# A change to a kernel

A Trainium2 kernel in raw Bass. Each change is traced through the code before it is run; then its result is given, and at the end why.

## The inputs

From the reference program:

~~~python
kernel_name = 'mk_adj_preln_d1_adj_r2_c5be2c'
_drawn_inputs = setup_inputs
def setup_inputs(seed: int=0):
    np.random.seed(seed)
    _w = jnp.asarray
    def _rec_inputs():
        import jax
        import jax.numpy as jnp
        _gk = jax.random.key(seed)
        x = -0.0005146 + 1 * jax.random.normal(jax.random.fold_in(_gk, 1), (8, 1024, 128), jnp.float32)
        _w = (1.0 + jnp.arange(1024, dtype=jnp.float32)) ** (-0.5)
        _w = _w / _w.mean()
        _pij = jnp.clip(0.015625 * _w[:, None] * _w[None, :], 0.0, 1.0)
        _a = jax.random.uniform(jax.random.fold_in(_gk, 2), (8, 1024, 1024)) < _pij
        adj = _a.astype(jnp.int32)
        return (x, adj)
    x, adj = _rec_inputs()
    def _L0_gnn_setup():
        import jax, jax.numpy as jnp
        import numpy as np
        B, N, C, OUT, S = (4, 1024, 128, 128, 25)
        DENSITY = 0.008
        key = jax.random.key(seed)
        kA, kX, kW = jax.random.split(key, 3)
        A = jax.random.bernoulli(kA, DENSITY, (B, N, N)).astype(jnp.int32)
        X = jax.random.normal(kX, (B, N, C), dtype=jnp.float32)
        W = jax.random.normal(kW, (2 * C, OUT), dtype=jnp.float32) * np.float32(1.0 / np.sqrt(2 * C))
        b = jnp.zeros((OUT,), dtype=jnp.float32)
        return {'A': A, 'X': X, 'W': W, 'b': b}
    _L0_gnn_all = _L0_gnn_setup()
    _L0_gnn_in = {k: v for k, v in _L0_gnn_all.items() if k in ('W', 'b')}
    del _L0_gnn_all
    return {'x': x, 'adj': adj, 'L0_gnn_W': _L0_gnn_in['W'], 'L0_gnn_b': _L0_gnn_in['b']}
def setup_inputs(seed=0):
    import zlib
    import numpy as np
    out = dict(_drawn_inputs(seed))
    spreads = {'L0_gnn_b': (0.0, 0.1)}
    factors = {}
    for name, (base, spread) in spreads.items():
        noise = np.random.default_rng([zlib.crc32(name.encode()), seed]).standard_normal(out[name].shape)
        drawn = base * np.exp(spread * noise) if base else spread * noise
        out[name] = jnp.asarray(drawn.astype(out[name].dtype))
    for name, factor in factors.items():
        out[name] = (out[name] * factor).astype(out[name].dtype)
    return out
~~~

## The kernel

This version passes the check below. Parts that the changes do not touch are left out, as marked.

~~~python
from contextlib import ExitStack
import concourse.bass as bass
from concourse import mybir
F32 = mybir.dt.float32
F16 = mybir.dt.float16
BF16 = mybir.dt.bfloat16
I32 = mybir.dt.int32
U32 = mybir.dt.uint32
ALU = mybir.AluOpType
ACT = mybir.ActivationFunctionType
AX = mybir.AxisListType
P = 128
NEIGHBOURS = 25
BASE = 4
EPS = 1e-5
SCALE = 4096.0
BIG = 128.0
def build(nc, x, adj, W, b, out):
    B, N, C = x.shape
    K = N // P
    ROWS = 512
    Q = ROWS // P
    GROUPS = B * N // ROWS
    PER_BATCH = N // ROWS
    UNROLL = 2 * PER_BATCH
    ITERS = GROUPS // UNROLL
    PAIRS = K // 2
# ... lines 28 to 33 stand in the diff
    SELECT_WITH, RANK_WITH = spread_over(7, 14), spread_over(6, 13)
    LATE_EARLY, LATE_WITH, COUNT_WITH, COUNT_USE, LATE_HOT_USES = 4, {4: (4, 5), 5: (6, 7)}, (6, 7), 8, (13, 14)
    LATE_USES, HIGH_USE, TURN_USE = {14: (0, 1), 15: (2, 3)}, 10, 15
    STATS_USES, MOMENTS_USE, GAIN_USE = (9, 10), 12, 5
    CHAINS, LINK = 4, 2
    SKEWS = 16 * (2 * CHAINS - 1)
    RING = 2 * K
    FIRST_RING = K + LATE_EARLY
    REST_AT, RANK_AT, LATE_AT = -LATE_EARLY, K - LATE_EARLY, 2 * K - LATE_EARLY
    TURNED = 16 * Q
# ... lines 44 to 52 stand in the diff
    kept_by_class = kept.rearrange("(p k) r -> p k r", k=K)
    with ExitStack() as ctx:
        def sb(name, shape, dt):
            return ctx.enter_context(nc.sbuf_tensor(name, shape, dt))
        def psum(name, shape, dt):
            return ctx.enter_context(nc.psum_tensor(name, shape, dt))
        def sem(name):
            return ctx.enter_context(nc.semaphore(name))
        ones = sb("ones", [P, P], BF16)
        eye = sb("eye", [P, P], BF16)
        eye32 = sb("eye32", [P, P], F32)
        upto = sb("upto", [P, P], BF16)
# ... lines 65 to 72 stand in the diff
        late_bias_i = sb("late_bias_i", [P, K], I32)
        bias_late = sb("bias_late", [P, 1], F32)
        bias_cut = sb("bias_cut", [P, 1], F32)
        bias_eps = sb("bias_eps", [P, 1], F32)
        bias_in = sb("bias_in", [3, C], F32)
        bias_part = sb("bias_part", [3, 3, C], BF16)
        bias_rest = sb("bias_rest", [3, 2, C], F32)
        bias_sum = sb("bias_sum", [3, 3, C], BF16)
        bias_parts = sb("bias_parts", [3, Q * C], BF16)
        w_in = sb("w_in", [P, 2, C], F32)
        w_scaled = sb("w_scaled", [P, 2, C], F32)
        adj_in = sb("adj_in", [P, 2, Q * N], I32)
        mask = sb("mask", [P, Q, N], BF16)
        mask_t = sb("mask_t", [P, K, ROWS], BF16)
        chosen = sb("chosen", [P, K, ROWS], BF16)
        picks = sb("picks", [P, K, ROWS], BF16)
        rank = sb("rank", [P, 2, K, ROWS], BF16)
# ... lines 90 to 99 stand in the diff
        stats = sb("stats", [P, K, 6], F32)
        moments = sb("moments", [P, K, 2], F32)
        held = sb("held", [P, 4], F32)
        spread = sb("spread", [P, K], F32)
        gain = sb("gain", [P, K], F32)
        h32 = sb("h32", [P, K, C], F32)
        h_hi = sb("h_hi", [P, 2, K, C], F16)
        h_lo = sb("h_lo", [P, 2, K, C], F16)
        hi_skew = sb("hi_skew", [P, 2, K, C], F16)
        lo_skew = sb("lo_skew", [P, 2, K, C], F16)
        h_t = sb("h_t", [P, 2, PER_BATCH, Q, P], F32)
        best = sb("best", [P, 2, 2, 2, ROWS], F32)
        agg_t = sb("agg_t", [P, ROWS], F32)
        xres = sb("xres", [P, 2, Q * C], F32)
        second_chosen = late_hot[:, :, :].bitcast(BF16)
        picked = [psum(f"picked{s}", [P, 2, ROWS], F32) for s in range(2)]
        ring = [psum(f"ring{s}", [P, ROWS], F32) for s in range(2)]
        side = psum("side", [P, ROWS], F32)
        final = psum("final", [P, ROWS], F32)
        turned_bank = [picked[n // 2][:, n % 2, :].bitcast(BF16).rearrange("p (k r) -> p k r", k=2) for n in range(PAIRS)]
        adj_first = [sem(f"adj_first{q}") for q in range(Q)]
        adj_loaded = [sem(f"adj_loaded{s}") for s in range(2)]
        xres_loaded = [sem(f"xres_loaded{s}") for s in range(2)]
        stored = [sem(f"stored{s}") for s in range(2)]
# ... lines 124 to 126 left out
        basics_made = sem("basics_made")
# ... lines 128 to 134 left out
        place_written = sem("place_written")
        chosen_made = sem("chosen_made")
        chosen_stored = sem("chosen_stored")
        picks_loaded = sem("picks_loaded")
        first_stored = [sem(f"first_stored{i}") for i in range(2)]
        first_loaded = sem("first_loaded")
        ring_read = sem("ring_read")
        first_ranked = sem("first_ranked")
        late_clamped = sem("late_clamped")
        late_made = sem("late_made")
        late_skewed = sem("late_skewed")
        h_skewed = sem("h_skewed")
        count_written = sem("count_written")
# ... lines 148 to 153 stand in the diff
        picked_copied = sem("picked_copied")
        picked_read = sem("picked_read")
        late_hot_made = [sem(f"late_hot_made{s}") for s in range(2)]
        late_written = [sem(f"late_written{s}") for s in range(2)]
        late_read = [sem(f"late_read{s}") for s in range(2)]
        fold_step = sem("fold_step")
        agg_made = sem("agg_made")
        final_written = sem("final_written")
        result_made = sem("result_made")
        stats_made = sem("stats_made")
        moments_made = sem("moments_made")
        spread_made = sem("spread_made")
        gain_made = sem("gain_made")
# ... lines 167 to 172 left out
        h_turned = sem("h_turned")
        block = ctx.enter_context(nc.Block())
        def over_groups(eng, step):
            with eng.Fori(0, ITERS - 1) as it:
                for u in range(UNROLL):
                    step(it, u)
            for u in range(UNROLL):
                step(ITERS - 1, u)
        def g_of(it, u):
            return it * UNROLL + u
        def batch_of(it, u):
            return it * (UNROLL // PER_BATCH) + u // PER_BATCH
        def at_end(it, u, ahead):
            return isinstance(it, int) and it * UNROLL + u + ahead >= GROUPS
        def ring_of(it, u):
            return (it * UNROLL + u) * RING + FIRST_RING
# ... lines 189 to 197 stand in the diff
                for r in range(CHAINS):
                    turn = LINK * r
                    sp.dma_start(dst[r::CHAINS, turn:K, :], src[r::CHAINS, 0:K - turn, :]).then_inc(signal, 16)
                    if r:
                        sp.dma_start(dst[r::CHAINS, 0:turn, :], src[r::CHAINS, K - turn:K, :]).then_inc(signal, 16)
            def skew_late(g):
                sp.wait_ge(late_made, PAIRS * (g + 1))
                skew(late_skew, late, late_skewed)
            def skew_h(batch, slot):
                sp.wait_ge(h_made, batch + 1)
                skew(hi_skew[:, slot], h_hi[:, slot], h_skewed)
                sp.wait_ge(lo_made, batch + 1)
                skew(lo_skew[:, slot], h_lo[:, slot], h_skewed)
            masks_due = sp.alloc_register("sp_masks_due")
            sp.reg_mov(masks_due, 0)
            def turn_masks():
                sp.reg_add(masks_due, masks_due, Q)
                for q in range(Q):
# ... lines 216 to 219 left out
            chosen_due = sp.alloc_register("sp_chosen_due")
            stored_due = sp.alloc_register("sp_stored_due")
            picks_due = sp.alloc_register("sp_picks_due")
            for due in (chosen_due, stored_due, picks_due):
                sp.reg_mov(due, 0)
            def store_chosen(first):
                for k in range(K):
                    sp.reg_add(chosen_due, chosen_due, 1)
                    if k == 0 and not first:
                        sp.wait_ge(picks_loaded, picks_due)
                    sp.wait_ge(chosen_made, chosen_due)
                    sp.dma_start(kept_by_block[k], (second_chosen if first else chosen)[:, k, :]).then_inc(chosen_stored, 16)
            def first_picks(i):
                part = slice(i * (P // 2), (i + 1) * (P // 2))
                sp.wait_ge(first_stored[i], 16 * HALF)
                sp.dma_start(picks[part, :, :], kept_by_class[part]).then_inc(first_loaded, 16)
            def load_picks(ranked):
                sp.reg_add(stored_due, stored_due, LANDED)
                sp.reg_add(picks_due, picks_due, 16)
                if ranked is not None:
                    sp.wait_ge(ring_read, ranked)
# ... lines 241 to 247 stand in the diff
                sp.dma_start(bias_in[i:i + 1, :], b.rearrange("(a n) -> a n", a=1)).then_inc(weights_loaded, 16)
            sp.reg_mov(masks_due, 3 * Q)
            sp.reg_mov(chosen_due, K)
            load_adj(1, 1)
            sp.wait_ge(mask_made, Q)
            load_adj(2, 0)
            for i in range(2):
                first_picks(i)
            sp.wait_ge(normed_made, 1)
            load_x(1)
            for q in range(Q):
                sp.wait_ge(mask_made, 2 * Q + q + 1)
                sp.dma_start_transpose(mask_t[:, :, q * P:(q + 1) * P], mask[:, q, :]).then_inc(mask_turned, 16)
# ... lines 261 to 268 left out
            def step(it, u):
                g = g_of(it, u)
                if not at_end(it, u, 4):
                    load_adj(g + 4, u % 2)
                if not at_end(it, u, 2):
                    store_chosen(False)
                    load_picks(ring_of(it, u) + RANK_AT + K)
                if u % PER_BATCH == PER_BATCH - 1 and not at_end(it, u, PER_BATCH + 1):
                    sp.wait_ge(normed_made, batch_of(it, u + 1) + 1)
                    load_x(batch_of(it, u + 1) + 1)
                if not at_end(it, u, 1):
                    skew_late(g + 1)
                if not at_end(it, u, 3):
                    turn_masks()
# ... lines 283 to 289 stand in the diff
            over_groups(sp, step)
        @block.gpsimd
# ... lines 292 to 298 stand in the diff
            nc.gpsimd.memset(bias_eps[:, :], EPS).then_inc(basics_made, 1)
            nc.gpsimd.memset(bias_late[:, :], -(BASE + 0.5)).then_inc(basics_made, 1)
            pool.wait_ge(basics_made, 8)
            line = dict(pattern=[[1, P]], channel_multiplier=-1, fill=0.0)
            nc.gpsimd.affine_select(out=eye[:, :], in_=ones[:, :], compare_op=ALU.is_equal, base=0, **line).then_inc(basics_made, 1)
            nc.gpsimd.affine_select(out=upto[:, :], in_=ones[:, :], compare_op=ALU.is_ge, base=0, **line).then_inc(basics_made, 1)
            nc.gpsimd.affine_select(out=eye32[:, :], in_=eye32[:, :], compare_op=ALU.is_equal, base=0, **line).then_inc(basics_made, 1)
            def low_part(batch, slot):
                pool.wait_ge(h_made, batch + 1)
                nc.gpsimd.tensor_tensor(h_lo[:, slot, :, :], h32[:, :, :], h_hi[:, slot, :, :], ALU.subtract).then_inc(lo_made, 1)
            scaled_due = pool.alloc_register("pool_scaled_due")
            pool.reg_mov(scaled_due, 0)
            def normalize(batch):
                pool.reg_add(scaled_due, scaled_due, 1)
                pool.wait_ge(gain_made, 2 * batch + 2)
                if isinstance(batch, int) and batch == 0:
                    pool.wait_ge(mask_made, Q)
                mean = moments[:, :, 0:1].to_broadcast([P, K, C])
                nc.gpsimd.tensor_tensor(h32[:, :, :], x_in[:, :, :], mean, ALU.subtract).then_inc(centred, 1)
                pool.wait_ge(centred, batch + 1)
                scale = gain[:, :].unsqueeze(2).to_broadcast([P, K, C])
                nc.gpsimd.tensor_tensor(h32[:, :, :], h32[:, :, :], scale, ALU.mult).then_inc(scaled, 1)
                pool.wait_ge(scaled, 1)
                pool.wait_ge(scaled, scaled_due)
                nc.gpsimd.tensor_scalar(h32[:, :, :], h32[:, :, :], 0.0, None, ALU.max).then_inc(normed_made, 1)
            most_due = pool.alloc_register("pool_most_due")
            others_due = pool.alloc_register("pool_others_due")
            normed_due = pool.alloc_register("pool_normed_due")
# ... lines 327 to 332 stand in the diff
                if normed:
                    pool.reg_add(normed_due, normed_due, 1)
                pool.wait_ge(late_reduced, 1)
                pool.wait_ge(late_reduced, most_due)
# ... lines 337 to 351 stand in the diff
                more = not at_end(it, u, 1)
                if more and u % PER_BATCH == PER_BATCH - 1:
                    normalize(batch_of(it, u + 1))
                fold_count(u % 2 if more else 0, u % 2)
                if more:
                    if u % PER_BATCH == PER_BATCH - 1:
                        low_part(batch_of(it, u + 1), ((u + 1) // PER_BATCH) % 2)
            over_groups(pool, step)
        @block.scalar
        def _(act):
            act.wait_ge(consts_made, 3)
            def await_masks(slot):
                act.reg_add(turned_due, turned_due, TURNED)
                act.reg_add(adj_due[slot], adj_due[slot], 16)
                act.wait_ge(mask_turned, TURNED)
                act.wait_ge(mask_turned, turned_due)
                act.wait_ge(adj_loaded[slot], adj_due[slot])
            def make_masks(slot, quarters):
                if 0 in quarters:
                    await_masks(slot)
                for q in quarters:
                    counts = adj_in[:, slot, q * N:(q + 1) * N].bitcast(U32)
                    nc.scalar.activation(mask[:, q, :], counts, ACT.Sign).then_inc(mask_made, 1)
            def stage(at, k, dst, bias):
                act.wait_ge(ring_written, at + k + 1)
                nc.scalar.activation(dst[:, k, :], ring[k % 2][:, :], ACT.Relu, bias=bias).then_inc(ring_read, 1)
            def choose(g, k):
                second = isinstance(g, int) and g == 1
                if k == 0 and not (isinstance(g, int) and g < 2):
                    act.wait_ge(chosen_stored, LANDED * (g - 1))
                act.wait_ge(place_written, g * K + k + 1)
                nc.scalar.activation((second_chosen if second else chosen)[:, k, :], side[:, :], ACT.Sign, bias=bias_cut[:, 0:1], scale=-1.0).then_inc(chosen_made, 1)
            def find_late(p, s, ranked):
                act.wait_ge(ring_read, ranked)
                nc.scalar.activation(late[:, 2 * p:2 * p + 2, :], rank[:, s, 2 * p:2 * p + 2, :], ACT.Sign,
                                     bias=bias_late[:, 0:1]).then_inc(late_made, 1)
            def spreads(batch):
# ... lines 389 to 399 stand in the diff
            turned_due = act.alloc_register("act_turned_due")
            adj_due = [act.alloc_register(f"act_adj_due{s}") for s in range(2)]
            act.reg_mov(turned_due, 0)
            for due in adj_due:
                act.reg_mov(due, 16)
            for n in range(2):
                act.wait_ge(block_turned, n + 1)
                nc.scalar.copy(mask_t[:, 2 * n:2 * n + 2, :], turned_bank[n]).then_inc(block_copied[0], 1)
            for k in range(K):
                choose(0, k)
                if k == 1:
                    spreads(0)
# ... lines 412 to 423 left out
            for k in range(LATE_EARLY):
                stage(K, k, late_rank, late_bias[:, k:k + 1])
            def step(it, u):
# ... lines 427 to 429 left out
                new_batch = more and u % PER_BATCH == PER_BATCH - 1
                batch, slot = batch_of(it, u + 1), ((u + 1) // PER_BATCH) % 2
                for use in range(PAIRS, USES):
                    for k in LATE_WITH.get(use, ()):
                        stage(at + REST_AT, k, late_rank, late_bias[:, k:k + 1])
# ... lines 435 to 440 left out
                    if use == TURN_USE and u % PER_BATCH == 0:
                        turned_h(batch_of(it, u), (u // PER_BATCH) % 2)
                if not at_end(it, u, 3):
                    make_masks((u + 1) % 2, range(Q))
                if u % PER_BATCH == 0 and not at_end(it, u, PER_BATCH):
                    spreads(batch_of(it, u) + 1)
                if more:
# ... lines 448 to 450 left out
                    for k in range(LATE_EARLY):
                        stage(at + LATE_AT, k, late_rank, late_bias[:, k:k + 1])
            over_groups(act, step)
        @block.tensor
        def _(pe):
# ... lines 456 to 458 left out
            def accumulate(at, k, terms):
                take(at + k)
                for i, (w, m) in enumerate(terms):
                    last = nc.tensor.matmul(ring[k % 2][:, :], w[:, :], m, start=(i == 0), stop=(i == len(terms) - 1))
                last.then_inc(ring_written, 1)
            def turn_blocks(g, q):
                pe.wait_ge(mask_made, Q * g + q + 1)
# ... lines 466 to 468 left out
                for k in range(K):
                    last = nc.tensor.transpose(turned_bank[k // 2][:, k % 2, q * P:(q + 1) * P], mask[:, q, k * P:(k + 1) * P], eye[:, :])
                    if q == Q - 1 and k % 2:
                        last.then_inc(block_turned, 1)
# ... lines 473 to 492 left out
            def late_ranks(g, at, k):
# ... lines 494 to 496 left out
                if k % LINK:
                    terms.append((half_ones, late_skew[:, k - 1, :]))
                accumulate(at, k, terms)
            def count(g, i):
                if i == 0:
                    pe.wait_ge(result_made, g + 1)
                for c in range(CHAINS):
                    last = nc.tensor.matmul(final[c * PART:(c + 1) * PART, :], half_ones[:, 0:PART], late_skew[:, LINK * c + i, :],
                                            start=(i == 0), stop=(i == LINK - 1), skip_group_check=True)
                if i == LINK - 1:
                    last.then_inc(count_written, 1)
            def turn_h(batch, chosen, counted):
                pe.wait_ge(normed_made, batch + 1)
                for n, bank in enumerate((side, final)):
                    if n == 0:
                        pe.wait_ge(chosen_made, chosen)
                    else:
                        pe.wait_ge(late_reduced, counted)
                    for j in range(4):
                        last = nc.tensor.transpose(bank[:, j * P:(j + 1) * P], h32[:, 4 * n + j, :], eye32[:, :])
                    last.then_inc(h_written, 1)
            def pick(dst, hi, lo, k, onehot, slot, start, stop):
                nc.tensor.matmul(dst, hi[:, slot, k, :], onehot, start=start, stop=False)
                return nc.tensor.matmul(dst, lo[:, slot, k, :], onehot, start=False, stop=stop)
            def pick_pair(g, use, slot):
# ... lines 522 to 528 left out
                for j in range(2):
                    last = pick(picked[p % 2][:, j, :], h_hi, h_lo, 2 * p + j, hot[:, t % 3, 2 * p + j, :], slot, True, True)
                last.then_inc(picked_written, 1)
            def project(g, it, u):
                slot = (u // PER_BATCH) % 2
                pe.wait_ge(result_made, g + 1)
                if u % PER_BATCH == 0:
                    pe.wait_ge(h_turned, 2 * batch_of(it, u) + 2)
                pe.wait_ge(late_reduced, g + 1)
                part = u % PER_BATCH
                nc.tensor.matmul(final[:, :], ones[0:3, :], bias_parts[:, :], start=True, stop=False)
                for q in range(Q):
                    nc.tensor.matmul(final[:, q * C:(q + 1) * C], h_t[:, slot, part, q, :], w_scaled[:, 0, :],
                                     start=False, stop=False)
                pe.wait_ge(agg_made, g + 1)
                for q in range(Q):
# ... lines 545 to 551 stand in the diff
                    pe.wait_ge(late_read[s], done + r + 1)
# ... lines 553 to 559 stand in the diff
            known_due = pe.alloc_register("pe_known_due")
            pe.reg_mov(known_due, 0)
            pe.wait_ge(basics_made, 11)
            pe.wait_ge(consts_made, 6)
            for q in range(Q):
                turn_blocks(0, q)
            for k in range(K):
                place(0, k)
            for q in range(Q):
                turn_blocks(1, q)
            pe.wait_ge(chosen_made, K)
            for k in range(3):
                place(1, k)
# ... lines 573 to 586 left out
            def step(it, u):
# ... lines 588 to 590 left out
                slot = (u // PER_BATCH) % 2
                next_slot = ((u + 1) // PER_BATCH) % 2
                new_batch = more and u % PER_BATCH == PER_BATCH - 1
                done = pe.snap(rounds_done)
                for use in range(PAIRS, USES):
                    if use == USES - 1 and u % PER_BATCH == 0:
                        pe.wait_ge(h_skewed, 2 * SKEWS * (batch_of(it, u) + 1))
                    pick_pair(g, use, slot)
                    for k in LATE_WITH.get(use, ()):
                        late_ranks(g, at + REST_AT, k)
                    if use in COUNT_WITH:
                        count(g, COUNT_WITH.index(use))
                    for k in RANK_WITH[use] if more else []:
                        ranks(g + 1, at + RANK_AT, k)
                    for k in SELECT_WITH[use] if not at_end(it, u, 2) else []:
# ... lines 606 to 621 stand in the diff
                        pe.wait_ge(lo_made, batch_of(it, u + 1) + 1)
                    for use in (0, 1):
                        pe.wait_ge(late_read[use], done + 1)
                        pick_pair(g + 1, use, next_slot)
                if more:
                    late_ranks(g + 1, at + LATE_AT, 0)
                    late_ranks(g + 1, at + LATE_AT, 1)
                    pick_pair(g + 1, 2, next_slot)
                    late_ranks(g + 1, at + LATE_AT, 2)
                    pick_pair(g + 1, 3, next_slot)
                    late_ranks(g + 1, at + LATE_AT, 3)
                project(g, it, u)
            over_groups(pe, step)
        @block.vector
        def _(dve):
            def first_mask(q):
                dve.wait_ge(adj_first[q], 16)
                nc.vector.tensor_scalar(mask[:, q, :], adj_in[:, 0, q * N:(q + 1) * N], 0.0, None, ALU.not_equal).then_inc(mask_made, 1)
            def next_mask(g, q):
                dve.wait_ge(block_turned, PAIRS * g)
                dve.wait_ge(adj_loaded[g % 2], 16)
                nc.vector.tensor_scalar(mask[:, q, :], adj_in[:, g % 2, q * N:(q + 1) * N], 0.0, None, ALU.not_equal).then_inc(mask_made, 1)
            def high_part(batch, slot):
                dve.wait_ge(normed_made, batch + 1)
                nc.vector.tensor_copy(h_hi[:, slot, :, :], h32[:, :, :]).then_inc(h_made, 1)
            def first_low():
                dve.wait_ge(h_made, 1)
                nc.vector.tensor_tensor(h_lo[:, 0, :, :], h32[:, :, :], h_hi[:, 0, :, :], ALU.subtract).then_inc(lo_made, 1)
# ... lines 650 to 652 left out
                    nc.vector.bn_stats(stats[:, k, :], x_in[:, k, :]).then_inc(stats_made, 1)
            def moments_of(batch):
                dve.wait_ge(stats_made, K * (batch + 1))
                nc.vector.memset(held[:, 3:4], 0.0)
                for k in range(K):
                    nc.vector.bn_aggr(moments[:, k, :], stats[:, k, :]).then_inc(moments_made, 1)
            def make_gain(batch):
                dve.wait_ge(spread_made, batch + 1)
                nc.vector.reciprocal(gain[:, :], spread[:, :]).then_inc(gain_made, 1)
                dve.wait_ge(gain_made, 2 * batch + 1)
                nc.vector.tensor_scalar(gain[:, :], gain[:, :], SCALE, None, ALU.mult).then_inc(gain_made, 1)
            def make_hot(t, s):
                nc.vector.tensor_scalar(hot[:, (t - 1) % 3, :, :], rank[:, s, :, :], float(t), None,
# ... lines 666 to 672 stand in the diff
                    dve.wait_ge(picked_copied, 2 * g + s + 1)
# ... lines 674 to 686 stand in the diff
                dve.wait_ge(xres_loaded[s], loaded)
                nc.vector.scalar_tensor_tensor(out=xres[:, s, :], in0=final[:, :], scalar=0.0, in1=xres[:, s, :],
                                               op0=ALU.max, op1=ALU.add).then_inc(result_made, 1)
            rounds_done = dve.alloc_register("dve_rounds_done")
            dve.reg_mov(rounds_done, 0)
            for i, opened in enumerate((result_made, late_read[0], late_read[1])):
                nc.vector.memset(held[:, i:i + 1], 0.0).then_inc(opened, 1)
            dve.wait_ge(basics_made, 11)
            nc.vector.tensor_copy(numbers[:, :], numbers_i[:, :]).then_inc(consts_made, 1)
            nc.vector.scalar_tensor_tensor(out=rank_w[:, :], in0=eye[:, :], scalar=BIG, in1=upto[:, :], op0=ALU.mult,
                                           op1=ALU.add).then_inc(consts_made, 1)
            nc.vector.tensor_scalar(late_bias[:, :], late_bias_i[:, :], 0.5, -BIG / 2, ALU.mult, ALU.add).then_inc(consts_made, 1)
            dve.wait_ge(consts_made, 2)
            nc.vector.tensor_scalar(half_w[:, :], rank_w[:, :], 0.5, None, ALU.mult).then_inc(consts_made, 1)
            nc.vector.scalar_tensor_tensor(out=select_w[:, :], in0=eye[:, :], scalar=-OUT_OF, in1=upto[:, :], op0=ALU.mult,
                                           op1=ALU.add).then_inc(consts_made, 1)
            dve.wait_ge(consts_made, 5)
            nc.vector.tensor_tensor(rest_w[:, :], ones[:, :], select_w[:, :], ALU.subtract).then_inc(consts_made, 1)
            for q in range(Q):
                first_mask(q)
            for n in (2, 3):
# ... lines 708 to 712 left out
            for q in range(Q):
# ... lines 714 to 717 left out
            for i in range(3):
                nc.vector.tensor_copy(bias_part[:, i, :], rest[:, :]).then_inc(bias_step, 1)
                dve.wait_ge(bias_step, 2 * i + 1)
                if i < 2:
                    nc.vector.tensor_tensor(bias_rest[:, i, :], rest[:, :], bias_part[:, i, :], ALU.subtract).then_inc(bias_step, 1)
# ... lines 723 to 725 left out
            for i in (1, 2):
                dve.wait_ge(bias_step, 5 + i)
                nc.vector.scalar_tensor_tensor(out=bias_sum[:, i, :], in0=bias_part[:, i, :], scalar=eye32[0:3, i:i + 1],
                                               in1=bias_sum[:, i - 1, :], op0=ALU.mult, op1=ALU.add).then_inc(bias_step, 1)
            dve.wait_ge(bias_step, 8)
            for q in range(Q):
# ... lines 732 to 737 left out
            for q in range(Q):
                next_mask(2, q)
            for k in range(1, K, 2):
                dve.wait_ge(ring_written, k + 1)
                nc.vector.tensor_scalar(rank[:, 0, k, :], ring[1][:, :], late_bias[:, 0:1], 0.0, ALU.add, ALU.max).then_inc(first_ranked, 1)
# ... lines 743 to 748 left out
            nc.vector.tensor_scalar(late[:, :, :], late[:, :, :], 2.0, -(2.0 * BASE + 1), ALU.mult, ALU.add).then_inc(late_made, PAIRS)
# ... lines 750 to 752 left out
            def step(it, u):
                g, s = g_of(it, u), u % 2
                at = ring_of(it, u)
                more = not at_end(it, u, 1)
                ahead = u % PER_BATCH == 0 and not at_end(it, u, PER_BATCH)
                for use in range(PAIRS, USES):
                    t, p = use // PAIRS, use % PAIRS
                    take_pair(g, use, s)
                    if use == 5:
                        make_hot(BASE, s)
                    if use == GAIN_USE and more and u % PER_BATCH == PER_BATCH - 1:
                        make_gain(batch_of(it, u + 1))
                    if use == HIGH_USE and more and u % PER_BATCH == PER_BATCH - 1:
                        high_part(batch_of(it, u + 1), ((u + 1) // PER_BATCH) % 2)
                    if use == COUNT_USE:
# ... lines 768 to 774 stand in the diff
                    if use == MOMENTS_USE and ahead:
                        moments_of(batch_of(it, u) + 1)
                if more:
# ... lines 778 to 795 stand in the diff
                nc.vector.tensor_tensor(best[:, s, 0, :, :], best[:, s, 0, :, :], best[:, s, 1, :, :], ALU.max).then_inc(fold_step, 1)
                dve.wait_ge(fold_step, g + 1)
                nc.vector.tensor_tensor(agg_t[:, :], best[:, s, 0, 0, :], best[:, s, 0, 1, :], ALU.max).then_inc(agg_made, 1)
                if more:
                    make_hot(2, 1 - s)
                    take_pair(g + 1, 2, 1 - s)
                    make_hot(3, 1 - s)
                if more:
                    take_pair(g + 1, 3, 1 - s)
                finish_group(g, s, 16 * (it * (UNROLL // 2) + u // 2 + 1))
            over_groups(dve, step)
_INS = ["x", "adj", "L0_gnn_W", "L0_gnn_b"]
# ... lines 808 to 823 left out
~~~

## The check

Each version is built for the chip and then run in the instruction-level simulator with its race detector on. The run must end, and the outputs must be finite and agree with the reference within bounds. A version can fail by a data race, a semaphore race, a deadlock, NaN or inf, wrong values, a read of memory that it has not written, or a refusal by the build. The simulator fills memory that was never written with NaN and refuses most reads of bytes that still belong to an earlier tile. The race detector takes semaphore waits and drains, with what follows from them, as order. Queue order serves between TensorE's matmuls and transposes, except in the row-tile case below; on another engine it does not order a compute instruction's write after an earlier compute instruction's read, whatever the distance. It also counts as data races, when nothing orders them, two engines on one PSUM bank and 32-partition quadrant, reads included; two matmuls from different row tiles of one tiling mode into one bank and quadrant; and two Pool instructions in which different Q7 cores both read or both write the same 16 partitions, the cores being counted from each operand's start partition. A wait on an engine's compute instruction covers its earlier compute instructions. Most reads of SBUF or PSUM bytes last written under another tensor's name are refused, padding included.

## Change 1, to the kernel above

~~~diff
--- before.py
+++ after.py
@@ -28,6 +28,7 @@
     HALF = K // 2
     PART = P // 4
     USES = BASE * PAIRS
+    WIDE = ROWS // 2
     READ = USES - 2
     def spread_over(first, last):
         return [[k for k in range(K) if use == first + k * (last - first + 1) // K] for use in range(USES)]
@@ -44,9 +45,9 @@
     assert C == P and K == 8 and PER_BATCH == 2 and BASE == 4
     LANDED = 16 * K
     OUT_OF = 64.0
-    adj_v = adj.rearrange("b (h p q) j -> (b h) p (q j)", p=P, q=Q)
-    xres_v = x.rearrange("b (h p q) c -> (b h) p (q c)", p=P, q=Q)
-    out_v = out.rearrange("b (h p q) c -> (b h) p (q c)", p=P, q=Q)
+    adj_v = adj.rearrange("b (h q p) j -> (b h) p q j", p=P, q=Q)
+    xres_v = x.rearrange("b (h q p) c -> (b h) p q c", p=P, q=Q)
+    out_v = out.rearrange("b (h q p) c -> (b h) p q c", p=P, q=Q)
     x_v = x.rearrange("b (p k) c -> b p (k c)", k=K)
     kept = nc.dram_tensor("kept", [N, ROWS], BF16, kind="Internal").ap()
     kept_by_block = kept.rearrange("(k p) r -> k p r", p=P)
@@ -65,8 +66,8 @@
         rank_w = sb("rank_w", [P, P], BF16)
         select_w = sb("select_w", [P, P], BF16)
         rest_w = sb("rest_w", [P, P], BF16)
-        numbers = sb("numbers", [P, 32], F32)
-        numbers_i = sb("numbers_i", [P, 32], I32)
+        numbers = sb("numbers", [P, 64], F32)
+        numbers_i = sb("numbers_i", [P, 64], I32)
         half_w = sb("half_w", [P, P], BF16)
         half_ones = sb("half_ones", [P, P], BF16)
         late_bias = sb("late_bias", [P, K], F32)
@@ -90,10 +91,11 @@
         late = sb("late", [P, K, ROWS], BF16)
         late_skew = sb("late_skew", [P, K, ROWS], BF16)
         late_rank = sb("late_rank", [P, K, ROWS], BF16)
-        late_most = sb("late_most", [P, 1], F32)
-        late_other = sb("late_other", [1, CHAINS], F32)
-        late_half = sb("late_half", [1, 1], F32)
-        late_rounds = sb("late_rounds", [P, 2], I32)
+        late_most = sb("late_most", [P, 2], F32)
+        late_other = sb("late_other", [1, CHAINS, 2], F32)
+        late_half = sb("late_half", [1, 2], F32)
+        late_full = sb("late_full", [1, 2], F32)
+        late_rounds = sb("late_rounds", [P, 2, 2], I32)
         hot = sb("hot", [P, 3, K, ROWS], F16)
         late_hot = sb("late_hot", [P, K, ROWS], F16)
         x_in = sb("x_in", [P, K, C], F32)
@@ -148,6 +150,8 @@
         late_reduced = sem("late_reduced")
         late_folded = sem("late_folded")
         late_halved = sem("late_halved")
+        late_joined = sem("late_joined")
+        rest_known = sem("rest_known")
         rounds_known = sem("rounds_known")
         hot_made = sem("hot_made")
         picked_written = sem("picked_written")
@@ -189,9 +193,9 @@
         @block.sync
         def _(sp):
             def load_adj(g, slot):
-                sp.dma_start(adj_in[:, slot, :], adj_v[g]).then_inc(adj_loaded[slot], 16)
+                sp.dma_start(adj_in[:, slot, :].rearrange("p (q j) -> p q j", q=Q), adj_v[g]).then_inc(adj_loaded[slot], 16)
             def load_xres(g, slot):
-                sp.dma_start(xres[:, slot, :], xres_v[g]).then_inc(xres_loaded[slot], 16)
+                sp.dma_start(xres[:, slot, :].rearrange("p (q c) -> p q c", q=Q), xres_v[g]).then_inc(xres_loaded[slot], 16)
             def load_x(batch):
                 sp.dma_start(x_in[:, :, :].rearrange("p k c -> p (k c)"), x_v[batch]).then_inc(x_loaded, 16)
             def skew(dst, src, signal):
@@ -241,7 +245,7 @@
                 sp.wait_ge(chosen_stored, stored_due)
                 sp.dma_start(picks[:, :, :], kept_by_class).then_inc(picks_loaded, 16)
             for q in range(Q):
-                sp.dma_start(adj_in[:, 0, q * N:(q + 1) * N], adj_v[0][:, q * N:(q + 1) * N]).then_inc(adj_first[q], 16)
+                sp.dma_start(adj_in[:, 0, q * N:(q + 1) * N], adj_v[0][:, q, :]).then_inc(adj_first[q], 16)
             load_x(0)
             sp.dma_start(w_in[:, :, :], W.rearrange("(s p) n -> p s n", p=P)).then_inc(weights_loaded, 16)
             for i in range(3):
@@ -283,7 +287,7 @@
                 if u % PER_BATCH == PER_BATCH - 1 and not at_end(it, u, 1):
                     skew_h(batch_of(it, u + 1), ((u + 1) // PER_BATCH) % 2)
                 sp.wait_ge(result_made, g + 2)
-                sp.dma_start(out_v[g], xres[:, u % 2, :]).then_inc(stored[u % 2], 16)
+                sp.dma_start(out_v[g], xres[:, u % 2, :].rearrange("p (q c) -> p q c", q=Q)).then_inc(stored[u % 2], 16)
                 sp.wait_ge(stored[u % 2], 16 * (it * (UNROLL // 2) + u // 2 + 1))
                 if not at_end(it, u, 2):
                     load_xres(g + 2, u % 2)
@@ -292,7 +296,7 @@
         def _(pool):
             nc.gpsimd.memset(ones[:, :], 1.0).then_inc(basics_made, 1)
             nc.gpsimd.memset(eye32[:, :], 1.0).then_inc(basics_made, 1)
-            nc.gpsimd.iota(numbers_i[:, :], pattern=[[1, 32]], base=0, channel_multiplier=0).then_inc(basics_made, 1)
+            nc.gpsimd.iota(numbers_i[:, :], pattern=[[1, 64]], base=0, channel_multiplier=0).then_inc(basics_made, 1)
             nc.gpsimd.iota(late_bias_i[:, :], pattern=[[0, CHAINS], [P, LINK]], base=1, channel_multiplier=1).then_inc(basics_made, 1)
             nc.gpsimd.memset(half_ones[:, :], 0.5).then_inc(basics_made, 1)
             nc.gpsimd.memset(bias_cut[:, :], NEIGHBOURS + 0.5 - OUT_OF).then_inc(basics_made, 1)
@@ -327,6 +331,8 @@
             pool.reg_mov(most_due, 0)
             pool.reg_mov(normed_due, 1)
             pool.reg_mov(others_due, 0)
+            halves_due = pool.alloc_register("pool_halves_due")
+            pool.reg_mov(halves_due, 0)
             def fold_count(normed, s):
                 pool.reg_add(most_due, most_due, 1)
                 pool.reg_add(others_due, others_due, CHAINS)
@@ -337,15 +343,25 @@
                 if normed:
                     pool.wait_ge(normed_made, normed_due)
                 for c in range(CHAINS):
-                    nc.gpsimd.tensor_scalar(late_other[:, c:c + 1], late_most[c * PART:c * PART + 1, :], LINK * P / 2 - 1, 1.0, ALU.add,
+                    nc.gpsimd.tensor_scalar(late_other[:, c, :], late_most[c * PART:c * PART + 1, :], LINK * P / 2, 1.0, ALU.add,
                                             ALU.max).then_inc(late_folded, 1)
                 pool.wait_ge(late_folded, CHAINS)
                 pool.wait_ge(late_folded, others_due)
-                nc.gpsimd.tensor_scalar(late_half[:, :], late_other[:, 0:1], late_other[:, 1:2], late_other[:, 2:3], ALU.max,
-                                        ALU.max).then_inc(late_halved, 1)
-                pool.wait_ge(late_halved, 1)
-                pool.wait_ge(late_halved, most_due)
-                nc.gpsimd.tensor_scalar(late_rounds[0:1, s:s + 1], late_half[:, :], late_other[:, 3:4], None, ALU.max).then_inc(rounds_known, 1)
+                for i in range(2):
+                    nc.gpsimd.tensor_scalar(late_half[:, i:i + 1], late_other[:, 0, i:i + 1], late_other[:, 1, i:i + 1], late_other[:, 2, i:i + 1],
+                                            ALU.max, ALU.max).then_inc(late_halved, 1)
+                pool.reg_add(halves_due, halves_due, 2)
+                pool.wait_ge(late_halved, 2)
+                pool.wait_ge(late_halved, halves_due)
+                nc.gpsimd.tensor_scalar(late_full[:, 1:2], late_half[:, 1:2], late_other[:, 3, 1:2], None, ALU.max).then_inc(late_joined, 1)
+                pool.wait_ge(late_joined, 1)
+                pool.wait_ge(late_joined, most_due)
+                nc.gpsimd.tensor_scalar(late_rounds[0:1, s, 1:2], late_full[:, 1:2], 1.0, None, ALU.max).then_inc(rounds_known, 1)
+                nc.gpsimd.tensor_scalar(late_full[:, 0:1], late_half[:, 0:1], late_other[:, 3, 0:1], late_full[:, 1:2], ALU.max,
+                                        ALU.subtract).then_inc(rest_known, 1)
+                pool.wait_ge(rest_known, 1)
+                pool.wait_ge(rest_known, most_due)
+                nc.gpsimd.tensor_scalar(late_rounds[0:1, s, 0:1], late_full[:, 0:1], 1.0, None, ALU.max).then_inc(rounds_known, 1)
             normalize(0)
             def step(it, u):
                 g = g_of(it, u)
@@ -389,11 +405,11 @@
                 act.wait_ge(moments_made, K * batch + K)
                 nc.scalar.activation(spread[:, :], moments[:, :, 1], ACT.Sqrt, bias=bias_eps[:, 0:1]).then_inc(spread_made, 1)
             def turned_h(batch, slot):
-                dst = h_t[:, slot, :, :, :].rearrange("c h q (a n) -> c n q h a", n=2)
+                dst = h_t[:, slot, :, :, :].rearrange("c h q (a n j) -> c n j (h q) a", n=2, j=4)
                 for n, bank in enumerate((side, final)):
                     act.wait_ge(h_written, 2 * batch + n + 1)
                     nc.scalar.copy(dst[:, n, :, :, :],
-                                   bank[:, :].rearrange("c (q h a) -> c q h a", q=Q, h=PER_BATCH)).then_inc(h_turned, 1)
+                                   bank[:, :].rearrange("c (j b a) -> c j b a", j=4, b=PER_BATCH * Q)).then_inc(h_turned, 1)
             def first_maxima(g, s, half):
                 act.wait_ge(picked_written, g * USES + s + 1)
                 nc.scalar.copy(best[:, half, s, :, :], picked[s][:, :, :]).then_inc(picked_copied, 1)
@@ -545,7 +561,7 @@
                     last = nc.tensor.matmul(final[:, q * C:(q + 1) * C], agg_t[:, q * P:(q + 1) * P], w_scaled[:, 1, :],
                                             start=False, stop=(q == Q - 1))
                 last.then_inc(final_written, 1)
-            def late_round(g, done, r, slot):
+            def late_round(g, done, r, slot, width):
                 for s in range(2):
                     pe.wait_ge(picked_read, (g + 1) * READ - 1 + s)
                     pe.wait_ge(late_hot_made[s], done + r + 1)
@@ -553,7 +569,8 @@
                     for j in range(2):
                         for i in range(LINK):
                             k = s * HALF + j * LINK + i
-                            last = pick(picked[s][:, j, :], hi_skew, lo_skew, k, late_hot[:, k, :], slot, i == 0, i == LINK - 1)
+                            last = pick(picked[s][:, j, 0:width], hi_skew, lo_skew, k, late_hot[:, k, 0:width], slot, i == 0,
+                                        i == LINK - 1)
                     last.then_inc(late_written[s], 1)
             rounds_done = pe.alloc_register("pe_rounds_done")
             pe.reg_mov(rounds_done, 0)
@@ -606,16 +623,18 @@
                         place(g + 2, k)
                     if use == TURN_USE and u % PER_BATCH == 0:
                         turn_h(batch_of(it, u), K * GROUPS if at_end(it, u, 2) else K * (g + 3), g + 1)
-                pe.reg_add(known_due, known_due, 1)
-                pe.wait_ge(rounds_known, 1)
+                pe.reg_add(known_due, known_due, 2)
+                pe.wait_ge(rounds_known, 2)
                 pe.wait_ge(rounds_known, known_due)
-                n = pe.value_load(late_rounds[0:1, u % 2:u % 2 + 1], min_val=1, max_val=NEIGHBOURS)
+                n = pe.value_load(late_rounds[0:1, u % 2, 1:2], min_val=1, max_val=NEIGHBOURS)
+                m = pe.value_load(late_rounds[0:1, u % 2, 0:1], min_val=1, max_val=NEIGHBOURS)
                 with pe.Fori(0, n) as r:
-                    late_round(g, done, r, slot)
+                    late_round(g, done, r, slot, ROWS)
                 pe.reg_add(rounds_done, rounds_done, n)
                 done = pe.snap(rounds_done)
-                late_round(g, done, 0, slot)
-                pe.reg_add(rounds_done, rounds_done, 1)
+                with pe.Fori(0, m) as r:
+                    late_round(g, done, r, slot, WIDE)
+                pe.reg_add(rounds_done, rounds_done, m)
                 if more:
                     done = pe.snap(rounds_done)
                     if new_batch:
@@ -666,7 +685,7 @@
                                         ALU.is_equal).then_inc(hot_made, 1)
             def count_rounds(g):
                 dve.wait_ge(count_written, g + 1)
-                nc.vector.tensor_reduce(late_most[:, :], final[:, :], AX.X, ALU.max).then_inc(late_reduced, 1)
+                nc.vector.tensor_reduce(late_most[:, :], final[:, :].rearrange("p (i r) -> p i r", i=2), AX.X, ALU.max).then_inc(late_reduced, 1)
             def take_pair(g, use, half):
                 s = use % 2
                 if use < PAIRS:
@@ -674,13 +693,13 @@
                 dve.wait_ge(picked_written, g * USES + use + 1)
                 nc.vector.tensor_tensor(best[:, half, s, :, :], picked[s][:, :, :], best[:, half, s, :, :],
                                         ALU.max).then_inc(picked_read, 1)
-            def take_late(s, i, done, r):
+            def take_late(s, i, done, r, width):
                 dve.wait_ge(late_written[i], done + r + 1)
-                nc.vector.tensor_tensor(best[:, s, i, :, :], picked[i][:, :, :], best[:, s, i, :, :],
+                nc.vector.tensor_tensor(best[:, s, i, :, 0:width], picked[i][:, :, 0:width], best[:, s, i, :, 0:width],
                                         ALU.max).then_inc(late_read[i], 1)
-            def make_late_hot(i, which):
+            def make_late_hot(i, which, width):
                 part = slice(i * HALF, (i + 1) * HALF)
-                nc.vector.tensor_scalar(late_hot[:, part, :], late_rank[:, part, :], which, None,
+                nc.vector.tensor_scalar(late_hot[:, part, 0:width], late_rank[:, part, 0:width], which, None,
                                         ALU.is_equal).then_inc(late_hot_made[i], 1)
             def finish_group(g, s, loaded):
                 dve.wait_ge(final_written, g + 1)
@@ -768,7 +787,7 @@
                         count_rounds(g)
                     if use in LATE_HOT_USES:
                         dve.wait_ge(ring_read, at + REST_AT + K)
-                        make_late_hot(LATE_HOT_USES.index(use), numbers[:, 1:2])
+                        make_late_hot(LATE_HOT_USES.index(use), numbers[:, 1:2], ROWS)
                     if use in STATS_USES and ahead:
                         half = STATS_USES.index(use)
                         stats_of(batch_of(it, u) + 1, range(half * HALF, (half + 1) * HALF))
@@ -778,18 +797,21 @@
                     dve.wait_ge(ring_read, at + RANK_AT + K)
                     make_hot(1, 1 - s)
                 done = dve.snap(rounds_done)
-                dve.wait_ge(rounds_known, 1)
-                dve.wait_ge(rounds_known, g + 1)
-                n = dve.value_load(late_rounds[0:1, s:s + 1], min_val=1, max_val=NEIGHBOURS)
+                dve.wait_ge(rounds_known, 2)
+                dve.wait_ge(rounds_known, 2 * g + 2)
+                n = dve.value_load(late_rounds[0:1, s, 1:2], min_val=1, max_val=NEIGHBOURS)
+                m = dve.value_load(late_rounds[0:1, s, 0:1], min_val=1, max_val=NEIGHBOURS)
                 with dve.Fori(0, n) as r:
                     for i in range(2):
-                        take_late(s, i, done, r)
-                        make_late_hot(i, numbers[:, bass.ds(r + 2, 1)])
+                        take_late(s, i, done, r, ROWS)
+                        make_late_hot(i, numbers[:, bass.ds(r + 2, 1)], ROWS)
                 dve.reg_add(rounds_done, rounds_done, n)
                 done = dve.snap(rounds_done)
-                for i in range(2):
-                    take_late(s, i, done, 0)
-                dve.reg_add(rounds_done, rounds_done, 1)
+                with dve.Fori(0, m) as r:
+                    for i in range(2):
+                        take_late(s, i, done, r, WIDE)
+                        make_late_hot(i, numbers[:, bass.ds(n + r + 2, 1)], WIDE)
+                dve.reg_add(rounds_done, rounds_done, m)
                 done = dve.snap(rounds_done)
                 for i in range(2):
                     dve.wait_ge(late_read[i], done + 1)
~~~

### Trace

1. The hunks in order.
 - `WIDE = 256` is a new constant.
 - `adj_v`, `xres_v`, `out_v` change row order from `(h p q)` to `(h q p)` and keep q as a separate dim.
 - `numbers`, `numbers_i` grow from 32 to 64 columns.
 - `late_most`, `late_other`, `late_half`, `late_rounds` gain a factor of two, and `late_full [1,2]` is new.
 - `late_joined`, `rest_known` are new semaphores.
 - SP: `load_adj`, `load_xres`, the first quarter loads and the store use 3-D views.
 - Pool: the iota covers 64; `fold_count` gets a new chain, and `rounds_known` rises by 2 a group.
 - ACT: `turned_h` gets a new column order.
 - PE: `late_round` takes a width; two value loads; a second `Fori(0, m)` replaces the single last round.
 - DVE: `count_rounds` reduces two halves; `take_late` and `make_late_hot` take a width; the second loop has both.

2. Row order. Column r = q*128+p of `mask_t` now holds row q*128+p of the group's 512. Does the rest agree? `agg_t[:, q*P:(q+1)*P]` gives output partition p and columns q*C onward of `final`; `xres` and `out_v` hold row q*128+p at `[p, q, c]`. They agree. For `h_t`, `x_v` puts node 8p+k on partition p, so column j*128+p of bank n is node 8p+4n+j. With p = b*16+a and b = h*4+q, the node is h*512+q*128+a*8+n*4+j, which is `(a n j)` in `dst`. The merge `(h q)` is regular: h steps 512 and q steps 128. Three free dims on either side match.

3. DMA views. Destination `[128, 4, 1024]` against `adj_v[g]` of `[128, 4, 1024]`: dim 0 is the partition, runs are 4 KiB, and each DMA still adds 16. `adj_v[0][:, q, :]` is `[128, 1024]`. The shapes fit.

4. Counts. `late` is ±1, so `half_ones` over two blocks gives count − 128. Adding `LINK * P / 2` = 128 and taking max with 1 gives max(count, 1) per chain. The reduction of `[P, 2, 256]` over X gives `[P, 2]`, columns 0–255 and 256–511. `late_full[1]` = F is the largest for the upper columns, and n = F. `late_full[0]` = largest of the lower columns − F, and m = max(that, 1). So upper columns get n rounds and lower ones n+m, at least their count. Sufficient. Extra rounds have an all-zero one-hot and yield 0, which `ALU.max` ignores since h is at least 0 after its own max with 0.

5. Pool ordering. `late_half` gets two increments and `halves_due` rises by 2. `late_full[1]` is waited for through `late_joined` with `most_due` before its readers; `late_full[0]` through `rest_known`. The next group overwrites these only after `late_reduced`, which DVE increments after its own wait `rounds_known >= 2g+2`, so earlier Pool reads are covered. `late_half` and `late_full` are on partition 0. Readers wait for 2 per group on PE (`known_due`) and DVE, so both values have been written.

6. Indices. `bass.ds(n + r + 2, 1)` reaches at most 25+24+2 = 51, below 64. `picked[s][:, j, 0:256]` with `start` overwrites columns 0–255 of its bank, and the take reads the same width. Nothing reads the stale upper half in these rounds, and the next `pick_pair` writes the full width.

7. Hot values. Initial `numbers[:, 1:2]` is rank 1; the first loop's round r makes r+2; the second loop's first round uses n+1, made by the first loop's last trip at full width. The second loop makes n+r+2. The ranks are right if PE reads each one after it is made.

8. Does the tally of `late_hot_made` still match? PE waits `late_hot_made[s], done + r + 1`, with `done` the sum of rounds run. The earlier code ran n+1 rounds and made 1 + n hots, equal. Now a group runs T = n+m rounds, and DVE makes 1 (at `LATE_HOT_USES`) + n + m hots, since the second loop contains `make_late_hot(i, numbers[:, bass.ds(n + r + 2, 1)], WIDE)` in every trip, the last included. That is T+1. `rounds_done` rises only by n and m on both engines, so the semaphore runs one ahead per group.

9. By hand, n = 3, m = 2 in group 0: T = 5. Group 0 waits for 1..5, and makes come as 1 initial, then 2, 3, 4, 5, 6: correct pairing, with the sixth surplus. Group 1 has done = 5. Round 0 waits for 6: already met by the surplus. Is the initial make ordered otherwise? `picked_read >= (g+1)*READ - 1 + s` = 27+s: READ is 14 per group, so s=0 needs the take of use 14 and s=1 that of use 15. The makes stand at uses 13 and 14, each before that take on DVE, so a wait on the take covers them. Round 0 is safe.

10. Group 1, round 1, s = 0. `late_hot_made[0] >= 5+1+1 = 7`: 6 from group 0 plus group 1's initial one is 7, so it is met before round 0's remake. `late_read[0] >= 7`: 1 opening + 5 + the take of round 0, so PE passes as soon as `take_late(0)` of round 0 ends. `picked_read` is long met. DVE's next instruction is `make_late_hot(0, ...)`, writing `late_hot[:, 0:4, :]`, and PE reads exactly those blocks in `late_hot[:, k, 0:width]`. `late_read` counts the take, which precedes the make, so it does not cover it. A wait on `late_read[1]` for that round comes only in PE's s = 1 part, afterwards. Nothing orders the write and the read.

11. Could it be hidden by a small T? n and m are each at least 1, so round 1 always exists, in the first loop or as the second loop's first trip. Later groups drift further: by group 2 the semaphore is two ahead. The values read would also be stale or mixed, but the detector meets the unordered pair first.

12. Remaining places. No wait lacks increments, so a hang is not in sight. ACT's wait before overwriting `late_rank` stands in lines left out; the surplus make reads `late_rank` too, but that is not needed for the finding.

13. Weighing: row order, counts, Pool chain and indices hold. The surplus `make_late_hot` in the last trip of the second loop puts `late_hot_made` one ahead, so from group 1's second round PE reads `late_hot` unordered with DVE's write. This holds on every schedule; wrong values would follow behind it. The forecast is a data race on `late_hot`.

Verdict before the run: it fails with a data race (chance of passing: 4 in 100).

### Result

The version failed with a data race.

~~~text
RaceCondition: Single-core race (core 0)
READ(late_hot) without proper synchronization with prior op WRITE(late_hot) which is DVE instruction #147, but this READ is only synchronized with DVE instructions through #146.
Prior Instruction I-4888 : DVE TensorScalarPtr out=[dt.float16@late_hot_set:[[4096, 128], [1, 2048]]] in=[dt.bfloat16@late_rank_set:[[4096, 128], [1, 2048]], dt.float32@numbers_set:R[DVE_tmp_4893][[64, 128], [1, 1]]] op0=AluOpType.is_equal reverse0=False op1=AluOpType.bypass reverse1=False apply_transpose=False is_tensor_scalar_addr=False is_scalar_tensor_tensor=False is_tensor_tensor_scan=False negate_second_output=False  update:S[late_hot_made0]++1
Current Instruction I-2607 :  PE Matmult wait:S[late_read0]>=R[PE_tmp_2603] out=[dt.float32@picked0_set:[[1024, 128], [1, 256]]] in=[dt.float16@late_hot_set:[[4096, 128], [1, 256]], dt.float16@hi_skew_set:[[2048, 128], [1, 128]]] start_tensor_calc=True stop_tensor_calc=False tile_size=(128, 128) tile_position=(0, 0) 
~~~

## Trying a fix

Steps 8 and 10 found this fault: the surplus make advances `late_hot_made0`. The message's PE Matmult waits on `late_read0` and is ordered only through DVE #146, the take; DVE #147 is the unprotected `late_hot` write. While PE's wait counts only the rounds run, each make needs one consuming round.

~~~diff
--- before.py
+++ after.py
@@ -635,5 +635,7 @@
                 with pe.Fori(0, m) as r:
                     late_round(g, done, r, slot, WIDE)
+                late_round(g, done, m, slot, WIDE)
                 pe.reg_add(rounds_done, rounds_done, m)
+                pe.reg_add(rounds_done, rounds_done, 1)
                 if more:
                     done = pe.snap(rounds_done)
@@ -812,5 +814,8 @@
                         take_late(s, i, done, r, WIDE)
                         make_late_hot(i, numbers[:, bass.ds(n + r + 2, 1)], WIDE)
+                for i in range(2):
+                    take_late(s, i, done, m, WIDE)
                 dve.reg_add(rounds_done, rounds_done, m)
+                dve.reg_add(rounds_done, rounds_done, 1)
                 done = dve.snap(rounds_done)
                 for i in range(2):
~~~

Each group now runs n + m + 1 rounds and makes 1 + n + m one-hots, so `late_hot_made` meets `rounds_done` again at every group boundary. The last round uses the narrow one-hot made by the preceding trip; its highest index is 51, below 64, and an empty rank adds zero. The remaining risks are register use for `done + m + 1` and a hidden fault in the new views or in waits left out. Chance of passing: 86 in 100.

The patched version passed the check.

The pass confirms that one consuming round per make closes the race, and that no second fault hid behind it in the simulator; the patched version was not run on a chip. This cures the fault. It gives up a little of the change: one narrow round beyond m in every group, zero-valued for the maximum. Reducing m on Pool by one where it exceeds 1 could take most of that back. The two hunks were tested only together.

## Why change 1 failed

A producer's total may stand for its latest item only while each group adds as many items as the consumer's counter grows. The rule is the code's own arithmetic. Before the change, the peeled last round consumed a one-hot without making another, which kept the two tallies equal. The Trainium skill's big-picture page says engines run in parallel and unsynchronized access is a real hazard: PE could read the previous or a half-written one-hot on a chip.

The trace in hindsight. The forecast was right. Step 8 decided it by counting T+1 makes against T rounds; steps 9 and 10 carried it to the unordered pair. The counts hold on recounting: 6 makes in group 0 for n = 3 and m = 2, then 7 with group 1's initial one, and 27 and 28 for the takes of uses 14 and 15. Step 11 had allowed that round 1 might be the second loop's first trip, which the narrow `[1, 256]` read against the full-width `[1, 2048]` write of the first loop bears out. The patched version keeps the row order, views, Pool chain and widths as the change wrote them, so its pass bears those steps out for the simulator. Step 12's `late_rank` remark rested on left-out lines.

To carry over. When a peeled last round is folded into a loop that also produces for the next round, recount increments per group against the counter in the consumer's wait: one surplus increment leaves the first group correct and opens a race in the next.
